# A change to a kernel

A Trainium2 kernel in raw Bass. Each change is traced through the code before it is run; then its result is given, and at the end why.

## The inputs

From the reference program:

~~~python
kernel_name = 'mk_adaln_attn_ffn_d1_seqx_r8_6bf23b'
~~~

The reference program's inputs, by name, type and shape:

~~~text
x: float32 [2, 512, 128]
cond_8: float32 [2, 8]
L0_cond_W_up: float32 [8, 256, 128]
L0_cond_b_up: float32 [8, 256]
L0_cond_W_gate: float32 [8, 256, 128]
L0_cond_b_gate: float32 [8, 256]
L0_cond_W_down: float32 [8, 128, 256]
L0_cond_b_down: float32 [8, 128]
L0_attn_Wq: float32 [128, 128]
L0_attn_bq: float32 [128]
L0_attn_Wk: float32 [128, 128]
L0_attn_bk: float32 [128]
L0_attn_Wv: float32 [128, 128]
L0_attn_bv: float32 [128]
L0_attn_Wo: float32 [128, 128]
L0_attn_bo: float32 [128]
L0_attn_conv_w: float32 [16, 16, 3]
L0_attn_conv_b: float32 [16]
L0_cond2_W_base: float32 [128, 128]
L0_cond2_b_base: float32 [128]
L0_cond2_As: float32 [8, 16, 128]
L0_cond2_Bs: float32 [8, 128, 16]
L0_ffn_wg: float32 [128, 8]
L0_ffn_w1: float32 [8, 128, 512]
L0_ffn_b1: float32 [8, 512]
L0_ffn_w2: float32 [8, 512, 128]
L0_ffn_b2: float32 [8, 128]
~~~

## The kernel

This version passes the check below. Parts that the changes do not touch are left out, as marked.

~~~python
import numpy as np
import concourse.bass as bass
from concourse import mybir
from contextlib import ExitStack
B, S, C = 2, 512, 128
H, DH, TAPS = 16, 8, 3
E, HE, HID = 8, 256, 512
T = B * S
NT = T // 128
QT = S // 128
G = 4
NG = H // G
U = G * QT
RING = 8
AHEAD = 4
TURN = 10
AT_PE = {(0, 10): 0, (0, 12): 3, (0, 14): 2, (1, 1): 6, (1, 3): 1, (1, 6): 7, (NG - 1, 10): 4, (NG - 1, 13): 5}
AT_ACT = {(0, 11): 0, (0, 14): 3, (0, 15): 2, (1, 7): 7, (NG - 1, 11): 4, (NG - 1, 14): 5}
AT_DVE = {(0, 13): 3, (1, 2): 6, (1, 4): 1, (1, 5): 7, (1, 6): 13, (1, 9): 8, (NG - 1, 10): 9, (NG - 1, 12): 10,
          (NG - 1, 14): 5}
CAP = T // E
VW = 32
NJ = HID // 128
BQ, BK, BO, BB, CW = 0, 1, 2, 3, 4
CB = CW + H * TAPS
B1 = CB + H
WG = B1 + E * NJ
LW = WG + E
BV = LW + B
NCOLS = BV + C
WU, EB = 0, HE
WGT = EB + 5
WD = WGT + HE
EW = WD + 2 * C
ID, TRI, IO8, IP, IOTA = 0, 128, 256, 264, 272
NCONST = IOTA + E * CAP
def build(nc, cond, wexp, xT, wqkvo, lora, cols, b2row, w1, w2, consts, out, swap):
    f32, f32r = mybir.dt.float32, mybir.dt.float32r
    u32 = mybir.dt.uint32
    ALU, ACT, AX = mybir.AluOpType, mybir.ActivationFunctionType, mybir.AxisListType
    with ExitStack() as ctx:
        def sb(name, shape, dt=f32):
            return ctx.enter_context(nc.sbuf_tensor(name, shape, dt))
        def sem(name):
            return ctx.enter_context(nc.semaphore(name))
        banks = [ctx.enter_context(nc.psum_tensor(n, [128, 512], f32))
                 for n in ("sc0", "sc1", "sc2", "sc3", "tp0", "tp1", "pvbank", "misc")]
        SC, TP, PV, MISC = banks[0:4], banks[4:6], banks[6], banks[7]
        FRONT = [banks[0:4], banks[4:8]]
# ... lines 50 to 73 left out
        RAW = sb("RAW", [128, S])
# ... lines 75 to 78 left out
        V = sb("V", [128, B, QT, H, DH])
# ... lines 80 to 91 left out
        PT = sb("PT", [128, 16 * S])
        rec = sb("rec", [128, QT, 2, G // 2])
        O = sb("O", [128, QT, C])
        OT = sb("OT", [128, S])
        q32 = [RAW, OT]
        x1T, zT = yT[:, 0, :], yT[:, 1, :]
        X1 = sb("X1", [128, NT, C])
        Zh = sb("Zh", [128, NT, C], f32r)
        Zl = sb("Zl", [128, NT, C], f32r)
        lg = sb("lg", [128, QT, E])
        es = sb("es", [128, QT, E])
# ... lines 103 to 108 left out
        SR = sb("SR", [128, T])
        D = sb("D", [128, NT, T], f32r)
        EOh, EOl = Zh, Zl
        flat = PT[:, :]
        half, cross_words = 8 * S, 4 * QT * 96
        PTA = flat[:, 0:half].rearrange("p (g k c) -> p g k c", g=G, k=QT)
        PTB = flat[:, half:half + 2 * cross_words].rearrange("p (w i k c) -> p w i k c", w=2, k=QT, i=4)
        PTC = flat[:, half + 2 * cross_words:16 * S].rearrange("p (w k c) -> p w k c", w=2, k=QT)
        staging = w2s[:, :, :, :].rearrange("p e j c -> p (e j c)")
        TB = staging[:, 0:2 * cross_words].rearrange("p (w i k c) -> p w i k c", w=2, k=QT, i=4)
        PTX = staging[:, cross_words:cross_words + 2048].rearrange("p (h k c) -> p h k c", h=2, k=QT)
        Ub = [[flat[:, (4 * b + i) * 512:(4 * b + i + 1) * 512] for i in range(2)] for b in range(B)]
        Tb = [[flat[:, (4 * b + 2 + i) * 512:(4 * b + 3 + i) * 512] for i in range(2)] for b in range(B)]
        Sb_ = [[flat[:, 4096 + (4 * b + i) * 512:4096 + (4 * b + i + 1) * 512] for i in range(2)] for b in range(B)]
        Hb = [[flat[:, 4096 + (4 * b + 2 + i) * 512:4096 + (4 * b + 3 + i) * 512] for i in range(2)] for b in range(B)]
        DT = flat[:, 0:1024]
        HT = [flat[:, 1024 + 512 * i:1536 + 512 * i].rearrange("p (j s) -> p j s", j=NJ) for i in range(2)]
        CT = flat[:, 2048:3072]
        OUT = flat[:, 3072:4096].rearrange("p (t m) -> p t m", t=NT)
        COMB = [[t[:, i, :] for t in (Qh, Ql, Kh, Kl) for i in range(2)],
                [D[:, e, 0:S] for e in range(E)]]
        EO = [ta, tc_]
        STAGE_BANK = [[MISC] * 8, [TP[0], SC[2], SC[3], TP[1], MISC, PV, SC[2], TP[0]]]
        names = """spare cond cmax cidx up0 up1 down0 down1 xt0 xt1 wq lora cols b2 w1 w2 cst outd
            hb bsc ones kpad vpad wefmm wefe
            mlp ut sm hm ymm yev qmm kmm vmm qev qhi qlo kev vev
            cw ac d kc hi lo sc mx ex tp tpx eva evx tb tm0 tm1 ts0 ts1 vst pv raw
            otr rcp on o2t ote wo x1 xtr xte zmm zte ztr zhi zlo lgm nl nla nr msk cum rt wfm wft wgm wge wpm wpe
            slt wze dg srm sre disp0 dsp dtea dted onr k0 kl0 eo hmm heva hevd eom eoh eol dt2
            cmb cte ftr fo""".split()
        s = {n: sem("s_" + n) for n in names}
        block = ctx.enter_context(nc.Block())
        def last_pair(b, g, u):
            return b == B - 1 and isinstance(g, int) and g == NG - 1 and u >= U // 2
        def by_blocks(b, g, u):
            return u % 8 in (0, 2, 4) and not last_pair(b, g, u)
        def by_pe(b, g, u):
            at = u % 8
            return 10 * (NG * b + g) + 5 * (u // 8) + (at // 2 if at % 2 == 0 or at < 7 or last_pair(b, g, u) else 4)
        def nth_blocks(b, g, u):
            return 6 * (NG * b + g) + 3 * (u // 8) + u % 8 // 2
        @block.sync
        def _(sp):
            sp.dma_start(condS[:, :], cond).then_inc(s["cond"], 16)
# ... lines 153 to 164 left out
            def cross(pair, w, gi):
                sp.wait_ge(s["tb"], 3 * pair + 3)
                sp.wait_ge(s["pv"], pair)
                sp.dma_start(swap[:, w, :, :], TB[:, w, :, :, :].rearrange("p i k c -> p i (k c)"))\
                    .then_inc(s[f"ts{w}"], 16)
                sp.wait_ge(s[f"ts{w}"], 16 * gi + 16)
                by_source = swap.rearrange("(i p) w j n -> p w j i n", i=4)
                for j in range(4):
                    sp.dma_start(PTB[32 * j:32 * j + 32, w, :, :, :].rearrange("p i k c -> p i (k c)"),
                                 by_source[:, w, j, :, :]).then_inc(s[f"tm{w}"], 16)
# ... lines 175 to 186 left out
        def _(pool):
# ... lines 188 to 194 left out
            def fetch_taps(hd, o, n):
                src = col[:, CW + TAPS * o:CW + TAPS * (o + 1)] if isinstance(o, int) else \
                    col[:, bass.ds(CW + TAPS * o, TAPS)]
                if not isinstance(hd, int) or hd > 1:
                    pool.wait_ge(s["d"], hd - 1)
                pool.tensor_copy(cwS[:, n, :], src).then_inc(s["cw"], 1)
            def low_half(hd, n):
                pool.wait_ge(s["cw"], hd + 2)
                pool.wait_ge(s["hi"], hd + 1)
                pool.tensor_tensor(Kl[:, n, :], kc[:, n, :], Kh[:, n, :].bitcast(f32), ALU.subtract)\
                    .then_inc(s["lo"], 1)
            def outer_taps(hd, b, n):
                pool.tensor_scalar(ta[:, :], Kp[:, b, 0:S], cwS[:, n, 0:1], 1.0, ALU.mult, ALU.mult)\
                    .then_inc(s["ac"], 1)
                pool.tensor_scalar(tc_[:, :], Kp[:, b, 2:S + 2], cwS[:, n, 2:3], 1.0, ALU.mult, ALU.mult)\
                    .then_inc(s["ac"], 1)
                pool.wait_ge(s["ac"], 2 * hd)
                if not isinstance(hd, int) or hd >= 2:
                    pool.wait_ge(s["kc"], hd - 1)
                pool.tensor_tensor(td[:, n, :], ta[:, :], tc_[:, :], ALU.add).then_inc(s["d"], 1)
# ... lines 215 to 226 left out
            def group(b, g):
                for j in range(G):
# ... lines 229 to 231 left out
                    if isinstance(g, int) and hd + 4 >= B * H:
# ... lines 233 to 236 left out
                        continue
                    fetch_taps(hd + 4, o - H if over else o, j % 2)
                    low_half(hd + 2, j % 2)
                    outer_taps(hd + 4, b + 1 if over else b, j % 2)
# ... lines 241 to 245 left out
        def _(act):
# ... lines 247 to 260 left out
            def y(b):
                act.wait_ge(s["ymm"], b + 1)
                act.activation(yT[:, b, :], FRONT[b][0][:, :], ACT.Identity, bias=we[:, b, EB + 4:EB + 5])\
                    .then_inc(s["yev"], 1)
            def keys(b):
                act.wait_ge(s["kmm"], b + 1)
                act.activation(Kp[:, b, 1:S + 1], FRONT[b][1][:, :], ACT.Identity, bias=col[:, BK:BK + 1])\
                    .then_inc(s["kev"], 1)
            def high_queries(b):
                act.wait_ge(s["qev"], b + 1)
                act.activation(Qh[:, b, :], q32[b][:, :], ACT.Copy).then_inc(s["qhi"], 1)
            def high_first(hd):
                act.wait_ge(s["kc"], hd + 1)
                act.activation(Kh[:, hd, :], kc[:, hd, :], ACT.Copy).then_inc(s["hi"], 1)
# ... lines 275 to 281 left out
            def high_half(hd, n):
                act.wait_ge(s["kc"], hd + 1)
                act.wait_ge(s["sc"], QT * (hd - 1))
                act.activation(Kh[:, n, :], kc[:, n, :], ACT.Copy).then_inc(s["hi"], 1)
            def exp(n, k):
                act.wait_ge(s["mx"], n + 2)
                act.activation(Pb[:, k, :], Pb[:, k, :], ACT.Exp, bias=nbias[:, k:k + 1], scale=-1.0)\
                    .then_inc(s["ex"], 1)
            def stage_values(b, g):
                act.wait_ge(s["pv"], 2 * (NG * b + g) + 1)
                src = V[:, b, :, bass.ds(G * g, G), :] if not isinstance(g, int) else \
                    V[:, b, :, G * g:G * g + G, :]
                act.activation(Vst[:, :, :, 0:DH], src, ACT.Copy).then_inc(s["vst"], 1)
            def after(b, k):
                tiles = slice(QT * b, QT * (b + 1))
                bank = STAGE_BANK[b][k]
                by_token = bank[:, :].rearrange("p (t m) -> p t m", t=QT)
                if k == 0:
                    act.wait_ge(s["o2t"], b + 1)
                    act.activation(OT[:, :], bank[:, :], ACT.Copy).then_inc(s["ote"], 1)
                elif k == 2:
                    act.wait_ge(s["zmm"], b + 1)
                    act.activation(zT, bank[:, :], ACT.Identity, bias=bz[:, b:b + 1]).then_inc(s["zte"], 1)
                elif k == 3:
                    act.wait_ge(s["nl"], b + 1)
                    act.activation(es[:, :, :], lg[:, :, :], ACT.Exp).then_inc(s["nla"], 1)
                elif k == 4:
                    act.wait_ge(s["xtr"], b + 1)
                    act.activation(X1[:, tiles, :], by_token, ACT.Copy).then_inc(s["xte"], 1)
                elif k == 5:
                    act.wait_ge(s["ztr"], b + 1)
                    act.activation(Zh[:, tiles, :], by_token, ACT.Copy).then_inc(s["zhi"], 1)
                elif k == 7:
                    act.wait_ge(s["srm"], b + 1)
                    act.activation(SR[:, S * b:S * (b + 1)], bank[:, :], ACT.Copy).then_inc(s["sre"], 1)
            def unit(b, g, u):
                n = U * (NG * b + g) + u
                hd = H * b + G * g + u // QT
                if b == 1 and isinstance(g, int) and (g, u) in AT_ACT:
                    after(0, AT_ACT[g, u])
                if u % 2 == 1 or u % 8 == 6 and not last_pair(b, g, u):
                    nth = by_pe(b, g, u)
                    bank = TP[1 if last_pair(b, g, u) else by_pe(0, 0, u) % 2]
                    half_tile = u % QT // 2
                    dst = PTA[:, u // QT % G, :, half_tile * 128:(half_tile + 1) * 128] if u % 2 else \
                        PTC[:, u // 8, :, :]
                    act.wait_ge(s["tp"], nth + 2)
                    act.activation(dst, bank[:, :].rearrange("p (k q) -> p k q", k=QT), ACT.Copy)\
                        .then_inc(s["eva"], 1)
                if not isinstance(g, int) or n + AHEAD < U * NG * B:
                    exp(n + AHEAD, (u + AHEAD) % RING)
                if u % QT == 3 and (not isinstance(g, int) or hd + 3 < B * H):
                    high_half(hd + 3, (u // QT + 1) % 2)
                if u == 9:
                    stage_values(b, g)
            for k in range(AHEAD):
                exp(k, k)
            high_half(2, 0)
            for u in range(TURN):
                if u == 2:
                    high_queries(1)
                elif u == 9:
                    act.wait_ge(s["vev"], B)
                    act.wait_ge(s["vpad"], 2)
                unit(0, 0, u)
            act.wait_ge(s["ones"], 1)
            act.wait_ge(s["cst"], 16)
            act.activation(ones_r[:, :], ones[:, :], ACT.Copy).then_inc(s["onr"], 1)
            act.activation(tri_r[:, :], cst[:, TRI:TRI + 128], ACT.Copy).then_inc(s["onr"], 1)
            with act.Fori(0, NG - 1) as g:
                for u in range(TURN, U + TURN):
                    unit(0, g + u // U, u % U)
            for u in range(TURN, U):
                unit(0, NG - 1, u)
            for u in range(NG * U):
                unit(1, u // U, u % U)
            for k in (0, 2, 3, 4, 5):
                after(1, k)
            act.wait_ge(s["dsp"], 1)
            act.activation(DT[:, 0:512], SC[0][:, :], ACT.Copy).then_inc(s["dtea"], 1)
            def hidden(e):
                act.wait_ge(s["hmm"], e + 1)
                if e >= 2:
                    act.wait_ge(s["eom"], e - 1)
                for j in range(NJ):
                    act.activation(HT[0][:, j, :], SC[2][:, j * 128:(j + 1) * 128], ACT.Relu,
                                   bias=col[:, B1 + NJ * e + j:B1 + NJ * e + j + 1]).then_inc(s["heva"], 1)
            after(1, 7)
            hidden(0)
            for e in range(E):
                if e % 2 == 1 and e + 1 < E:
                    hidden(e + 1)
                act.wait_ge(s["eo"], e + 1)
                act.activation(EOh[:, e, :], EO[e % 2][:, 0:C], ACT.Copy).then_inc(s["eoh"], 1)
            for i in range(NT // 2):
                act.wait_ge(s["cmb"], 1 + i // 2)
                act.activation(CT[:, i * 256:(i + 1) * 256], (PV, MISC)[i // 2][:, i % 2 * 256:(i % 2 + 1) * 256],
                               ACT.Copy).then_inc(s["cte"], 1)
        @block.vector
        def _(dve):
            dve.memset(nbias[:, 0:1], 0.0)
            dve.memset(nbias[:, 1:2], 0.0).then_inc(s["raw"], 1)
            dve.memset(nbias[:, 2:3], 0.0).then_inc(s["mx"], 1)
            dve.memset(nbias[:, 3:4], 0.0).then_inc(s["on"], 1)
            dve.memset(spare[:, 0:2], 0.0).then_inc(s["spare"], 1)
            dve.wait_ge(s["cond"], 16)
            for b in range(B):
                dve.max(cmax[:, 8 * b:8 * b + 8], condS[:, E * b:E * b + E]).then_inc(s["cmax"], 1)
            for b in range(B):
                dve.wait_ge(s["cmax"], b + 1)
# ... lines 392 to 398 left out
            for b in range(B):
                dve.wait_ge(s[f"up{b}"], 16)
                dve.tensor_scalar(hb[:, b, :], we[:, b, EB:EB + 2], 0.5, None, ALU.mult).then_inc(s["hb"], 1)
                dve.wait_ge(s["wefmm"], B)
                dve.tensor_tensor(weff[:, b, :], MISC[:, b * C:(b + 1) * C], lo_w[:, 2, :], ALU.add)\
                    .then_inc(s["wefe"], 1)
            def middle_tap(hd, b, o, n):
                at = CW + TAPS * o + 1
                w = col[:, at:at + 1] if isinstance(o, int) else col[:, bass.ds(at, 1)]
                dve.wait_ge(s["d"], hd)
                if not isinstance(hd, int) or hd > 2:
                    dve.wait_ge(s["lo"], hd - 2)
                elif hd == 2:
                    dve.wait_ge(s["kl0"], 1)
                dve.scalar_tensor_tensor(kc[:, n, :], Kp[:, b, 1:S + 1], w, td[:, n, :], ALU.mult, ALU.add)\
                    .then_inc(s["kc"], 1)
# ... lines 415 to 424 left out
            def queries(b):
                dve.wait_ge(s["qmm"], b + 1)
                dve.tensor_scalar(q32[b][:, :], FRONT[b][2][:, :], col[:, BQ:BQ + 1], -float(DH) ** -0.5,
                                  ALU.add, ALU.mult).then_inc(s["qev"], 1)
            def low_queries(b):
                dve.wait_ge(s["qhi"], b + 1)
                dve.tensor_tensor(Ql[:, b, :], q32[b][:, :], Qh[:, b, :].bitcast(f32), ALU.subtract)\
                    .then_inc(s["qlo"], 1)
            def values(b):
                dve.wait_ge(s["vmm"], b + 1)
                bv = col[:, BV:BV + C].rearrange("p (a c) -> p a c", a=1).broadcast_to([128, QT, C])
                dve.tensor_tensor(V[:, b, :, :, :].rearrange("p k h d -> p k (h d)"),
                                  FRONT[b][3][:, :].rearrange("p (k c) -> p k c", k=QT), bv, ALU.add)\
                    .then_inc(s["vev"], 1)
            def first_head():
                dve.wait_ge(s["kev"], 1)
                dve.wait_ge(s["kpad"], 2 * B)
                dve.tensor_scalar(kw[:, :], Kp[:, 0, 0:S], col[:, CW:CW + 1], None, ALU.mult).then_inc(s["k0"], 1)
                queries(0)
                dve.wait_ge(s["k0"], 1)
                dve.scalar_tensor_tensor(kv[:, :], Kp[:, 0, 2:S + 2], col[:, CW + 2:CW + 3], kw[:, :],
                                         ALU.mult, ALU.add).then_inc(s["k0"], 1)
                dve.wait_ge(s["k0"], 2)
                dve.scalar_tensor_tensor(kc[:, 0, :], Kp[:, 0, 1:S + 1], col[:, CW + 1:CW + 2], kv[:, :],
                                         ALU.mult, ALU.add).then_inc(s["kc"], 1)
# ... lines 450 to 455 left out
            def maximum(n, k, o):
                cb = col[:, CB + o:CB + o + 1] if isinstance(o, int) else col[:, bass.ds(CB + o, 1)]
                dve.wait_ge(s["sc"], n + 1)
                dve.tensor_scalar(Pb[:, k, :], SC[k % 4][:, :], cb, None, ALU.subtract, ALU.min,
                                  accum_out=nbias[:, k:k + 1]).then_inc(s["mx"], 1)
            def raw_out(b, g):
                dve.wait_ge(s["pv"], 2 * (NG * b + g) + 1)
                dve.wait_ge(s["otr"], NG * b + g)
                dve.tensor_copy(RAW[:, :], PV[:, :]).then_inc(s["raw"], 1)
            def normalise(b, g):
                dve.wait_ge(s["otr"], NG * b + g + 1)
                t = MISC[:, :].rearrange("p (i t j w) -> p t i j w", i=2, t=QT, j=2)
                dve.reciprocal(rec[:, :, :, :], t[:, :, :, :, DH]).then_inc(s["rcp"], 1)
                dve.wait_ge(s["rcp"], NG * b + g)
                if isinstance(g, int):
                    at = (g - 1) % NG * G * DH
                    dst = O[:, :, at:at + G * DH]
                else:
                    dst = O[:, :, bass.ds(G * DH * (g - 1), G * DH)]
                for i in range(2):
# ... lines 476 to 478 left out
            def over_experts(a):
                return a.rearrange("p (t a) -> p t a", a=1).broadcast_to([128, QT, E])
            io8 = cst[:, IO8:IO8 + E].rearrange("p (a e) -> p a e", a=1).broadcast_to([128, QT, E])
            lmax, ssum, gmax, idx, pos, s1 = (r1[:, i, :] for i in range(6))
            def after(b, k):
                tiles = slice(QT * b, QT * (b + 1))
                bank = MISC if k > 7 else STAGE_BANK[b][k]
                n = [9 * b + {6: 4, 13: 7}.get(k, 0)]
                def step(ins):
                    n[0] += 1
                    ins.then_inc(s["nr"], 1)
                    dve.wait_ge(s["nr"], n[0])
                if k == 1:
                    dve.wait_ge(s["wo"], b + 1)
                    dve.scalar_tensor_tensor(x1T, bank[:, :], col[:, BO:BO + 1], xTs[:, S * b:S * (b + 1)],
                                             ALU.add, ALU.add).then_inc(s["x1"], 1)
                elif k == 5:
                    dve.wait_ge(s["zhi"], b + 1)
                    dve.tensor_tensor(Zl[:, tiles, :], bank[:, :].rearrange("p (t m) -> p t m", t=QT),
                                      Zh[:, tiles, :].bitcast(f32), ALU.subtract).then_inc(s["zlo"], 1)
                elif k == 3:
                    L = bank[:, 0:QT * E].rearrange("p (t e) -> p t e", e=E)
                    dve.wait_ge(s["lgm"], b + 1)
                    step(dve.tensor_reduce(lmax, L, AX.X, ALU.max))
                    step(dve.tensor_tensor(eq[:, :, :], L, over_experts(lmax), ALU.is_equal))
                    step(dve.scalar_tensor_tensor(eq[:, :, :], eq[:, :, :], -float(E), io8, ALU.mult, ALU.add))
                    step(dve.tensor_reduce(idx, eq[:, :, :], AX.X, ALU.min))
                    dve.scalar_tensor_tensor(mask[:, tiles, :], io8, -float(E), over_experts(idx),
                                             ALU.add, ALU.is_equal).then_inc(s["msk"], 1)
                    dve.tensor_tensor(lg[:, :, :], L, over_experts(lmax), ALU.subtract).then_inc(s["nl"], 1)
                elif k == 6:
                    dve.wait_ge(s["cum"], b + 1)
                    cum = bank[:, 64:64 + QT * E].rearrange("p (t e) -> p t e", e=E)
                    step(dve.tensor_tensor(eq[:, :, :], cum, mask[:, tiles, :].bitcast(f32), ALU.mult))
                    step(dve.tensor_reduce(pos, eq[:, :, :], AX.X, ALU.add))
                    step(dve.scalar_tensor_tensor(s1, idx, float(CAP), pos, ALU.mult, ALU.add))
                    dve.scalar_tensor_tensor(slot[:, tiles], pos, float(CAP), s1, ALU.is_le, ALU.mult)\
                        .then_inc(s["slt"], 1)
                elif k == 13:
                    dve.wait_ge(s["nla"], b + 1)
                    step(dve.tensor_reduce(ssum, es[:, :, :], AX.X, ALU.add))
                    step(dve.reciprocal(gmax, ssum))
                    dve.scalar_tensor_tensor(gval[:, tiles], pos, float(CAP), gmax, ALU.is_le, ALU.mult)\
                        .then_inc(s["rt"], 1)
                elif k == 7:
                    dve.wait_ge(s["slt"], b + 1)
                    per_token = slot[:, tiles].rearrange("p (q a) -> p q a", a=1).broadcast_to([128, QT, 128])
                    dve.tensor_tensor(diag[:, :, :], ident.rearrange("p (a c) -> p a c", a=1)
                                      .broadcast_to([128, QT, 128]), per_token, ALU.mult).then_inc(s["dg"], 1)
                elif k in (8, 9, 10, 11):
                    t = QT * b + k - 8
                    dve.wait_ge(s["slt"], b + 1)
                    dve.tensor_scalar(D[:, t, :], cst[:, IOTA:IOTA + T], slot[:, t:t + 1], None, ALU.is_equal)\
                        .then_inc(s["disp0"], 1)
            def weights(k):
                at = MISC[:, B * C + B:B * C + B + B * E].rearrange("p (b e) -> p b e", e=E)
                if k == 0:
                    dve.wait_ge(s["wfm"], 1)
                    dve.tensor_copy(weffT[:, :, :], MISC[:, 0:B * C].rearrange("p (b m) -> p b m", b=B))\
                        .then_inc(s["wft"], 1)
                elif k == 1:
                    dve.wait_ge(s["wgm"], 1)
                    dve.tensor_copy(wz[:, :, :], MISC[:, 0:B * C].rearrange("p (b m) -> p b m", b=B))\
                        .then_inc(s["wze"], 1)
                    dve.tensor_scalar(bz[:, :], MISC[:, B * C:B * C + B], col[:, BB:BB + 1], None, ALU.add)\
                        .then_inc(s["wze"], 1)
                    dve.tensor_copy(weffg, at).then_inc(s["wge"], 1)
                    dve.wait_ge(s["wze"], 2)
                    for b in range(B):
                        dve.tensor_scalar(bzg[:, b, :], col[:, WG:WG + E], bz[:, b:b + 1], None, ALU.mult)\
                            .then_inc(s["wge"], 1)
                else:
                    dve.wait_ge(s["wpm"], 1)
                    dve.tensor_copy(wzg, at).then_inc(s["wpe"], 1)
            def unit(b, g, u):
                n = U * (NG * b + g) + u
                m, j = u + AHEAD, u // QT
                if not (isinstance(g, int) and b + g == 0):
                    if u == 8:
                        raw_out(b, g)
                    elif u == 9:
                        normalise(b, g)
                if b == 1 and isinstance(g, int) and (g, u) in AT_DVE:
                    after(0, AT_DVE[g, u])
                if not isinstance(g, int) or n + AHEAD < U * NG * B:
                    over = isinstance(g, int) and G * g + m // QT >= H
                    if not isinstance(g, int) or n >= 4:
                        gone = (b, g, u - 4) if u >= 4 else (b, g - 1, u + U - 4)
                        if by_blocks(*gone):
                            dve.wait_ge(s["tb"], nth_blocks(*gone) + 1)
                        elif last_pair(*gone) and u % 2 == 0:
                            dve.wait_ge(s["tpx"], (u - 4 - U // 2) // 2 + 1)
                        else:
                            dve.wait_ge(s["tp"], by_pe(*gone) + 2)
                    maximum(n + AHEAD, m % RING, G * g + m // QT - (H if over else 0))
                half_tile, w = u % QT // 2, u // (2 * QT)
                if last_pair(b, g, u) and u % 2 == 0:
                    dve.wait_ge(s["tpx"], (u - U // 2) // 2 + 1)
                    if u == U // 2:
                        dve.wait_ge(s["ts1"], 16 * (B * NG - 1))
                    dve.tensor_copy(PTX[:, j % 2, :, half_tile * 128:(half_tile + 1) * 128],
                                    TP[0][:, :].rearrange("p (k q) -> p k q", k=QT))\
                        .then_inc(s["evx"], 1)
                elif by_blocks(b, g, u):
                    if u % (2 * QT) == 0 and (not isinstance(g, int) or b + g > 0):
                        dve.wait_ge(s[f"ts{w}"], 16 * (NG * b + g))
                    dve.wait_ge(s["ex"], n + 2)
                    at = 64 * (j % 2) + 32 * half_tile
                    dve.transpose(TB[:, w, :, :, at:at + 32].rearrange("p i k c -> p k i c"),
                                  Pb[:, u % RING, :].rearrange("p (k i c) -> p k i c", i=4, c=32)).then_inc(s["tb"], 1)
                if u % QT == 2 and (not isinstance(g, int) or H * b + G * g + j + 3 < B * H):
                    over = isinstance(g, int) and G * g + j + 3 >= H
                    middle_tap(H * b + G * g + j + 3, b + 1 if over else b,
                               G * g + j + 3 - (H if over else 0), (j + 1) % 2)
            for k in range(AHEAD):
                maximum(k, k, 0)
# ... lines 595 to 608 left out
                    unit(0, g + u // U, u % U)
            for u in range(TURN, 2 * U):
                unit(0, NG - 2 + u // U, u % U)
            dve.wait_ge(s["cst"], 16)
            for u in range(NG * U):
                unit(1, u // U, u % U)
            def spread(e, b):
                dve.tensor_scalar(COMB[b][e], SR[:, S * b:S * (b + 1)], cst[:, IP + e:IP + e + 1],
                                  None, ALU.is_equal).then_inc(s["dt2"], 1)
            dve.wait_ge(s["pv"], 4 * NG + 1)
            dve.wait_ge(s["otr"], B * NG)
            dve.tensor_copy(RAW[:, 0:384], PV[:, 0:384]).then_inc(s["raw"], 1)
            dve.wait_ge(s["pv"], 4 * NG + 2)
            dve.tensor_copy(RAW[:, 384:512], SC[3][:, 0:128]).then_inc(s["raw"], 1)
            dve.wait_ge(s["sre"], 1)
            spread(0, 0)
            spread(1, 0)
            normalise(1, NG)
            after(0, 11)
            for e in range(2, 6):
                spread(e, 0)
            for k in (3, 1, 5, 6, 8, 9, 10, 11, 7, 13):
                after(1, k)
            spread(6, 0)
            spread(7, 0)
            dve.wait_ge(s["dsp"], 2)
            dve.tensor_copy(DT[:, 512:1024], SC[1][:, :]).then_inc(s["dted"], 1)
            dve.wait_ge(s["b2"], 16)
            for e in range(E):
                if e % 2 == 0:
                    dve.wait_ge(s["hmm"], e + 2)
                    if e >= 2:
                        dve.wait_ge(s["eom"], e)
                    for j in range(NJ):
                        at = B1 + NJ * (e + 1) + j
                        dve.tensor_scalar(HT[1][:, j, :], SC[3][:, j * 128:(j + 1) * 128],
                                          col[:, at:at + 1], 0.0, ALU.add, ALU.max).then_inc(s["hevd"], 1)
                if e == 0:
                    dve.wait_ge(s["sre"], 2)
                spread(e, 1)
                dve.wait_ge(s["eom"], e + 1)
                if e >= 2:
                    dve.wait_ge(s["eoh"], e - 1)
                    dve.wait_ge(s["eol"], e - 1)
                dve.tensor_tensor(EO[e % 2][:, 0:C], TP[e % 2][:, 0:C], b2s[:, e * C:(e + 1) * C], ALU.add)\
                    .then_inc(s["eo"], 1)
                dve.wait_ge(s["eoh"], e + 1)
                dve.tensor_tensor(EOl[:, e, :], EO[e % 2][:, 0:C], EOh[:, e, :].bitcast(f32), ALU.subtract)\
                    .then_inc(s["eol"], 1)
            for t in range(NT):
                dve.wait_ge(s["ftr"], t // 2 + 1)
                dve.scalar_tensor_tensor(OUT[:, t, :], SC[t // 2][:, t % 2 * 128:(t % 2 + 1) * 128],
                                         gval[:, t:t + 1], X1[:, t, :], ALU.mult, ALU.add).then_inc(s["fo"], 1)
        @block.tensor
        def _(pe):
            def keep_busy(bank, n):
                for _ in range(n):
                    pe.matmul(bank[:, 0:128], ones[:, :], ones[:, :], start=True, stop=True)
            pe.wait_ge(s["ones"], 1)
            keep_busy(SC[0], 10)
            pe.wait_ge(s["lora"], 16)
            for b in range(B):
                pe.wait_ge(s["bsc"], b + 1)
                pe.matmul(MISC[:, b * C:(b + 1) * C], lo_w[:, 0, :], bs[:, b, :], start=True, stop=True)\
                    .then_inc(s["wefmm"], 1)
            for b in range(B):
# ... lines 675 to 685 left out
            def gated(b):
                pe.wait_ge(s["ut"], 4 * b + 2)
                for i in range(2):
                    pe.wait_ge(s["hm"], 2 * b + i + 1)
                    mm = pe.matmul(FRONT[b][0][:, :], we[:, b, WD + i * C:WD + (i + 1) * C], Hb[b][i],
                                   start=(i == 0), stop=(i == 1))
                mm.then_inc(s["ymm"], 1)
            def project(b):
                bank = FRONT[b]
                pe.wait_ge(s["yev"], b + 1)
                pe.matmul(bank[1][:, :], wq[:, 1, :], yT[:, b, :], start=True, stop=True).then_inc(s["kmm"], 1)
                pe.matmul(bank[2][:, :], wq[:, 0, :], yT[:, b, :], start=True, stop=True).then_inc(s["qmm"], 1)
                for k in range(QT):
                    mm = pe.matmul(bank[3][:, k * 128:(k + 1) * 128], yT[:, b, k * 128:(k + 1) * 128], wq[:, 2, :],
                                   start=True, stop=True)
                mm.then_inc(s["vmm"], 1)
# ... lines 702 to 705 left out
            def scores(n, hd, b, u):
                k, q = u % 4, u % QT
                qh, ql = Qh[:, b, q * 128:(q + 1) * 128], Ql[:, b, q * 128:(q + 1) * 128]
                h2 = (u // QT) % 2
                if q == 0:
                    pe.wait_ge(s["hi"], hd + 1)
                    pe.wait_ge(s["lo"], hd)
                pe.wait_ge(s["mx"], n - 2)
                pe.matmul(SC[k][:, :], ql, Kh[:, h2, :], start=True, stop=False)
                pe.matmul(SC[k][:, :], qh, Kl[:, h2, :], start=False, stop=False)
                pe.matmul(SC[k][:, :], qh, Kh[:, h2, :], start=False, stop=True).then_inc(s["sc"], 1)
            def outputs(pair, w, gi):
                pe.wait_ge(s["eva"], 5 * pair + 6)
# ... lines 719 to 722 left out
                for k in range(QT):
                    for f in range(2):
                        for i in range(2):
                            at = 32 * (2 * f + i)
                            bank, v = PV[at:at + VW, 256 * w:256 * w + 256], Vst[:, k, 2 * w + i, :]
                            ends = dict(start=(k == 0), stop=(k == QT - 1))
                            if f:
                                mm = pe.matmul(bank, v, PTA[:, 2 * w + i, k, :], **ends)
                            elif i == 0:
                                pe.matmul(bank, v, PTB[:, w, :, k, 0:64].rearrange("p i (t c) -> p t i c", t=2), **ends)
                            else:
                                t = k // 2
                                for kk in (2 * k % QT, 2 * k % QT + 1):
                                    x = PTC[:, w, kk, :] if t else PTB[:, w, :, kk, 64:96]
                                    pe.matmul(bank[:, 128 * t:128 * t + 128], Vst[:, kk, 2 * w + i, :], x,
                                              start=(kk == 0), stop=(kk == QT - 1))
                mm.then_inc(s["pv"], 1)
            def last_outputs(l):
                bank = (PV[:, 256:384], SC[3][:, 0:128])[l]
                pe.wait_ge(s["evx"], 3 + l)
                pe.wait_ge(s["eva"], 10 * B * NG - 1 + l)
                for k in range(QT):
                    for f in range(2):
                        for i in range(2):
                            at = 32 * (2 * f + i)
                            x = (PTX[:, i, k], PTA[:, 2 + i, k])[f][:, 128 * l:128 * l + 128]
                            mm = pe.matmul(bank[at:at + VW, :], Vst[:, k, 2 + i, :], x,
                                           start=(k == 0), stop=(k == QT - 1))
                mm.then_inc(s["pv"], 1)
            def turn(bank, src, name):
                for q in range(QT):
                    mm = pe.transpose(bank[:, q * 128:(q + 1) * 128], src(q), ident)
                mm.then_inc(s[name], 1)
            def by_token(b, g):
                pe.wait_ge(s["on"], 2 * (NG * b + g) - 1)
                if b and not isinstance(g, int):
                    pe.wait_ge(s["sre"], 1)
                elif b:
                    pe.wait_ge(s["sre" if g else "wze"], 1 if g else 2)
                pe.wait_ge(s["vev"], B)
                pe.wait_ge(s["raw"], NG * b + g + 1)
                turn(MISC, lambda j: RAW[:, j * 128:(j + 1) * 128], "otr")
            def project_x(b):
                if b == 0:
                    pe.wait_ge(s["ote"], b + 1)
                pe.matmul(STAGE_BANK[b][2][:, :], weff[:, b, :], xTs[:, S * b:S * (b + 1)], start=True, stop=False)
            def gate_inputs(b):
                bank = STAGE_BANK[b][3]
                if b == 0:
                    pe.wait_ge(s["on"], 2 * NG + 1)
                    pe.wait_ge(s["wge"], B + 1)
                    pe.wait_ge(s["wpe"], 1)
                pe.matmul(bank[:, 0:QT * E].rearrange("p (t e) -> p t e", e=E), ones[:, :],
                          bzg[:, b:b + 1, :].broadcast_to([128, QT, E]), start=True, stop=False)
                for q in range(QT):
                    pe.matmul(bank[:, q * E:(q + 1) * E], xTs[:, S * b + q * 128:S * b + (q + 1) * 128],
                              weffg[:, b, :], start=False, stop=False)
            def earlier_tiles(at):
                for p in range(QT):
                    pe.matmul(at, ones_r[:, :], mask[:, p:p + 1, :].broadcast_to([128, QT, E]),
                              start=(p == 0), stop=False)
            def weights(k):
                at = MISC[:, B * C + B:B * C + B + B * E].rearrange("p (b e) -> p b e", e=E)
                if k == 0:
                    pe.wait_ge(s["vev"], B)
                    for i in range(B):
                        mm = pe.transpose(MISC[:, i * C:(i + 1) * C], weff[:, i, :], ident)
                    mm.then_inc(s["wfm"], 1)
                elif k == 1:
                    pe.wait_ge(s["wft"], 1)
                    for i in range(B):
                        pe.matmul(MISC[:, i * C:(i + 1) * C], wq[:, 4, :], weff[:, i, :], start=True, stop=True)
                        pe.matmul(MISC[:, B * C + i:B * C + i + 1], weff[:, i, :], col[:, BO:BO + 1],
                                  start=True, stop=True)
                        mm = pe.matmul(at[:, i, :], weffT[:, i, :], col[:, WG:WG + E], start=True, stop=True)
                    mm.then_inc(s["wgm"], 1)
                else:
                    pe.wait_ge(s["wge"], B + 1)
                    for i in range(B):
                        mm = pe.matmul(at[:, i, :], wq[:, 4, :], weffg[:, i, :], start=True, stop=True)
                    mm.then_inc(s["wpm"], 1)
            def after(b, k):
                bank = MISC if k > 7 else STAGE_BANK[b][k]
                if k == 0:
                    pe.wait_ge(s["on"], 2 * NG * (b + 1) + 1)
                    turn(bank, lambda q: O[:, q, :], "o2t")
                elif k == 1:
                    if b == 0:
                        pe.wait_ge(s["slt"], 1)
                    pe.wait_ge(s["ote"], b + 1)
                    pe.matmul(bank[:, :], wq[:, 3, :], OT[:, :], start=True, stop=True).then_inc(s["wo"], 1)
                elif k == 2:
                    if b == 0:
                        pe.wait_ge(s["nl"], 1)
                        project_x(b)
                    pe.wait_ge(s["ote"], b + 1)
                    pe.wait_ge(s["wze"], 2)
                    pe.matmul(bank[:, :], wz[:, b, :], OT[:, :], start=False, stop=True).then_inc(s["zmm"], 1)
                elif k == 3:
                    pe.wait_ge(s["ote"], b + 1)
                    if b == 0:
                        gate_inputs(b)
                    for q in range(QT):
                        mm = pe.matmul(bank[:, q * E:(q + 1) * E], OT[:, q * 128:(q + 1) * 128], wzg[:, b, :],
                                       start=False, stop=(q == QT - 1))
                    mm.then_inc(s["lgm"], 1)
                elif k == 4:
                    pe.wait_ge(s["x1"], b + 1)
                    if b == 0:
                        pe.wait_ge(s["on"], 2 * (2 * NG - 1) + 1)
                    turn(bank, lambda q: x1T[:, q * 128:(q + 1) * 128], "xtr")
                elif k == 5:
                    if b == 0:
                        pe.wait_ge(s["xte"], 1)
                    pe.wait_ge(s["zte"], b + 1)
                    turn(bank, lambda q: zT[:, q * 128:(q + 1) * 128], "ztr")
                elif k == 6:
                    at = bank[:, 64:64 + QT * E].rearrange("p (t e) -> p t e", e=E)
                    pe.wait_ge(s["zte"], b + 1)
                    if b == 0:
                        pe.wait_ge(s["onr"], 2)
                    else:
                        earlier_tiles(at)
                    pe.wait_ge(s["msk"], b + 1)
                    mm = pe.matmul(at, tri_r[:, :], mask[:, QT * b:QT * (b + 1), :], start=(b == 0), stop=False)
                    for p in range(QT * b, QT * (b + 1) - 1):
                        first = p + 1 - QT * b
                        mm = pe.matmul(at[:, first:, :], ones_r[:, :],
                                       mask[:, p:p + 1, :].broadcast_to([128, QT - first, E]),
                                       start=False, stop=(p == QT * (b + 1) - 2))
                    mm.then_inc(s["cum"], 1)
                elif k == 7:
                    pe.wait_ge(s["dg"], b + 1)
                    pe.wait_ge(s["x1"], b + 1)
                    pe.matmul(bank[:, :], ones_r[:, :], diag[:, :, :], start=True, stop=True).then_inc(s["srm"], 1)
            def unit(b, g, u):
                gi = NG * b + g
                n, m = U * gi + u, u + AHEAD
                if not isinstance(g, int) or n + AHEAD < U * NG * B:
                    over = isinstance(g, int) and G * g + m // QT >= H
                    scores(n + AHEAD, H * b + G * g + m // QT, b + 1 if over else b, m)
                if not by_blocks(b, g, u):
                    pe.wait_ge(s["ex"], n + 2)
                    nth = by_pe(b, g, u)
                    if last_pair(b, g, u):
                        bank = TP[u % 2]
                        if u % 2 == 0 and u > U // 2:
                            pe.wait_ge(s["evx"], (u - U // 2) // 2)
                        else:
                            pe.wait_ge(s["eva"], nth + 1)
                    else:
                        bank = TP[by_pe(0, 0, u) % 2]
                        if not isinstance(g, int) or nth > 0:
                            pe.wait_ge(s["eva"], nth)
                    for k in range(QT):
                        mm = pe.transpose(bank[:, k * 128:(k + 1) * 128],
                                          Pb[:, u % RING, k * 128:(k + 1) * 128], ident)
                    mm.then_inc(s["tpx" if last_pair(b, g, u) and u % 2 == 0 else "tp"], 1)
                if u == U // 2 - 1 and not (isinstance(g, int) and b + g == 0):
                    outputs(2 * gi - 1, 1, gi - 1)
                elif u == U - 1:
                    outputs(2 * gi, 0, gi)
                if u == 8 and not (isinstance(g, int) and b + g == 0):
                    by_token(b, g)
                if b == 1 and isinstance(g, int) and (g, u) in AT_PE:
                    after(0, AT_PE[g, u])
            pe.wait_ge(s["qhi"], 1)
            pe.wait_ge(s["qlo"], 1)
            pe.wait_ge(s["hi"], 1)
            pe.wait_ge(s["kl0"], 1)
            for k in range(AHEAD):
                if k == AHEAD - 1:
                    pe.wait_ge(s["vev"], 1)
                qh, ql = Qh[:, 0, k * 128:(k + 1) * 128], Ql[:, 0, k * 128:(k + 1) * 128]
                pe.matmul(SC[k][:, :], ql, Kh[:, 0, :], start=True, stop=False)
                pe.matmul(SC[k][:, :], qh, Kl[:, 0, :], start=False, stop=False)
                pe.matmul(SC[k][:, :], qh, Kh[:, 0, :], start=False, stop=True).then_inc(s["sc"], 1)
            pe.wait_ge(s["cst"], 16)
            pe.transpose(TP[0][:, 0:128], ones[:, :], ident).then_inc(s["tp"], 1)
            pe.transpose(TP[0][:, 128:256], ones[:, :], ident).then_inc(s["pv"], 1)
            pe.transpose(TP[0][:, 256:384], ones[:, :], ident).then_inc(s["otr"], 1)
            pe.wait_ge(s["kev"], B)
            for u in range(TURN):
                unit(0, 0, u)
                if u in (5, 7, 9):
                    weights((u - 5) // 2)
            pe.wait_ge(s["qev"], B)
            with pe.Fori(0, NG - 1) as g:
                for u in range(TURN, U + TURN):
                    unit(0, g + u // U, u % U)
            pe.wait_ge(s["qhi"], B)
            pe.wait_ge(s["qlo"], B)
            for u in range(TURN, U):
                unit(0, NG - 1, u)
            for u in range(NG * U):
                unit(1, u // U, u % U)
            last_outputs(0)
            def dispatch(t, h):
                pe.wait_ge(s["disp0"], t + 1)
                pe.matmul(SC[h][:, :], Zl[:, t, :], D[:, t, 512 * h:512 * (h + 1)], start=(t == 0), stop=False)
                mm = pe.matmul(SC[h][:, :], Zh[:, t, :], D[:, t, 512 * h:512 * (h + 1)],
                               start=False, stop=(t == NT - 1))
                if t == NT - 1:
                    mm.then_inc(s["dsp"], 1)
            pe.wait_ge(s["mx"], U * NG * B + 1)
            pe.wait_ge(s["zlo"], 1)
            dispatch(0, 0)
            dispatch(0, 1)
            last_outputs(1)
            pe.wait_ge(s["on"], 2 * B * NG - 1)
            for i in range(QT):
                pe.wait_ge(s["raw"], B * NG + (1 if i < QT - 1 else 2))
                mm = pe.transpose(MISC[:, i * 128:(i + 1) * 128], RAW[:, i * 128:(i + 1) * 128], ident)
            mm.then_inc(s["otr"], 1)
            dispatch(1, 0)
            dispatch(1, 1)
            after(1, 0)
            project_x(1)
            gate_inputs(1)
            for k in (3, 2, 1, 4, 5):
                after(1, k)
            dispatch(2, 0)
            dispatch(2, 1)
            keep_busy(TP[0], 4)
            after(1, 6)
            dispatch(3, 0)
            dispatch(3, 1)
            keep_busy(TP[0], 3)
            for t in range(QT, NT):
                for h in range(2):
                    dispatch(t, h)
            after(1, 7)
            def up(e):
                pe.wait_ge(s["dtea" if e < E // 2 else "dted"], 1)
                if e >= 2:
                    pe.wait_ge(s[("heva", "hevd")[e % 2]], NJ * (e // 2))
                for j in range(NJ):
                    mm = pe.matmul(SC[2 + e % 2][:, j * 128:(j + 1) * 128], w1s[:, e, j * 128:(j + 1) * 128],
                                   DT[:, e * CAP:(e + 1) * CAP], start=True, stop=True)
                mm.then_inc(s["hmm"], 1)
            def down(e):
                if e >= 2:
                    pe.wait_ge(s["eol"], e - 1)
                bank = TP[e % 2][:, 0:C]
                for j in range(NJ):
                    pe.wait_ge(s[("heva", "hevd")[e % 2]], NJ * (e // 2) + j + 1)
                    mm = pe.matmul(bank, HT[e % 2][:, j, :], w2s[:, e, j, :], start=(j == 0), stop=(j == NJ - 1))
                mm.then_inc(s["eom"], 1)
            def combine(e):
                pe.wait_ge(s["eol"], e + 1)
                pe.wait_ge(s["dt2"], E + e + 1)
                for b, bank in enumerate((PV, MISC)):
                    m = COMB[b][e]
                    pe.matmul(bank[:, :], EOl[:, e, :], m, start=(e == 0), stop=False)
                    mm = pe.matmul(bank[:, :], EOh[:, e, :], m, start=False, stop=(e == E - 1))
                    if e == E - 1:
                        mm.then_inc(s["cmb"], 1)
            pe.wait_ge(s["w1"], 16)
            pe.wait_ge(s["w2"], 16)
            up(0)
            up(1)
            pe.wait_ge(s["sre"], B)
            for e in range(E):
                down(e)
                if e + 2 < E:
                    up(e + 2)
                if e:
                    combine(e - 1)
            combine(E - 1)
            for i in range(NT // 2):
                pe.wait_ge(s["cte"], i + 1)
                for t in range(2 * i, 2 * i + 2):
                    mm = pe.transpose(SC[i][:, t % 2 * 128:(t % 2 + 1) * 128], CT[:, t * 128:(t + 1) * 128], ident)
                mm.then_inc(s["ftr"], 1)
def kernel(**a):
    import concourse.bacc as bacc
    from concourse.bass_utils import run_bass_kernel_spmd
    a = {k: np.asarray(v) for k, v in a.items()}
    f = np.float32
    p = "L0_cond_"
    parts = [a[p + "W_up"].transpose(0, 2, 1),
             a[p + "b_up"].reshape(E, 2, 128).transpose(0, 2, 1),
             a[p + "b_gate"].reshape(E, 2, 128).transpose(0, 2, 1),
# ... lines 1006 to 1035 left out
    arrays = {"in_" + k: np.ascontiguousarray(v) for k, v in arrays.items()}
    nc = bacc.Bacc("TRN2", target_bir_lowering=False, num_devices=1)
    args = [nc.dram_tensor(k, v.shape, mybir.dt.from_np(v.dtype), kind="ExternalInput").ap()
            for k, v in arrays.items()]
    out = nc.dram_tensor("out", (T, C), mybir.dt.float32, kind="ExternalOutput").ap()
    swap = nc.dram_tensor("swap", (128, 2, 4, 384), mybir.dt.float32, kind="Internal").ap()
# ... lines 1042 to 1045 left out
~~~

## The check

Each version is built for the chip and then run in the instruction-level simulator with its race detector on. The run must end, and the outputs must be finite and agree with the reference within bounds. A version can fail by a data race, a semaphore race, a deadlock, NaN or inf, wrong values, a read of memory that it has not written, or a refusal by the build. The simulator fills memory that was never written with NaN and refuses most reads of bytes that still belong to an earlier tile.

## Change 1, to the kernel above

~~~diff
--- before.py
+++ after.py
@@ -128,7 +128,7 @@
         COMB = [[t[:, i, :] for t in (Qh, Ql, Kh, Kl) for i in range(2)],
                 [D[:, e, 0:S] for e in range(E)]]
         EO = [ta, tc_]
-        STAGE_BANK = [[MISC] * 8, [TP[0], SC[2], SC[3], TP[1], MISC, PV, SC[2], TP[0]]]
+        STAGE_BANK = [[MISC] * 8, [TP[0], TP[1], SC[3], TP[1], MISC, PV, MISC, SC[0]]]
         names = """spare cond cmax cidx up0 up1 down0 down1 xt0 xt1 wq lora cols b2 w1 w2 cst outd
             hb bsc ones kpad vpad wefmm wefe
             mlp ut sm hm ymm yev qmm kmm vmm qev qhi qlo kev vev
@@ -355,7 +355,7 @@
                 unit(0, NG - 1, u)
             for u in range(NG * U):
                 unit(1, u // U, u % U)
-            for k in (0, 2, 3, 4, 5):
+            for k in (0, 2, 3, 5):
                 after(1, k)
             act.wait_ge(s["dsp"], 1)
             act.activation(DT[:, 0:512], SC[0][:, :], ACT.Copy).then_inc(s["dtea"], 1)
@@ -366,8 +366,9 @@
                 for j in range(NJ):
                     act.activation(HT[0][:, j, :], SC[2][:, j * 128:(j + 1) * 128], ACT.Relu,
                                    bias=col[:, B1 + NJ * e + j:B1 + NJ * e + j + 1]).then_inc(s["heva"], 1)
+            hidden(0)
             after(1, 7)
-            hidden(0)
+            after(1, 4)
             for e in range(E):
                 if e % 2 == 1 and e + 1 < E:
                     hidden(e + 1)
@@ -627,12 +628,14 @@
             after(0, 11)
             for e in range(2, 6):
                 spread(e, 0)
-            for k in (3, 1, 5, 6, 8, 9, 10, 11, 7, 13):
+            for k in (3, 6, 8, 5, 9, 10, 11):
+                after(1, k)
+            dve.wait_ge(s["dsp"], 2)
+            dve.tensor_copy(DT[:, 512:1024], SC[1][:, :]).then_inc(s["dted"], 1)
+            for k in (1, 7, 13):
                 after(1, k)
             spread(6, 0)
             spread(7, 0)
-            dve.wait_ge(s["dsp"], 2)
-            dve.tensor_copy(DT[:, 512:1024], SC[1][:, :]).then_inc(s["dted"], 1)
             dve.wait_ge(s["b2"], 16)
             for e in range(E):
                 if e % 2 == 0:
@@ -838,8 +841,8 @@
                     turn(bank, lambda q: zT[:, q * 128:(q + 1) * 128], "ztr")
                 elif k == 6:
                     at = bank[:, 64:64 + QT * E].rearrange("p (t e) -> p t e", e=E)
-                    pe.wait_ge(s["zte"], b + 1)
                     if b == 0:
+                        pe.wait_ge(s["zte"], 1)
                         pe.wait_ge(s["onr"], 2)
                     else:
                         earlier_tiles(at)
@@ -929,29 +932,28 @@
             dispatch(0, 0)
             dispatch(0, 1)
             last_outputs(1)
+            gate_inputs(1)
             pe.wait_ge(s["on"], 2 * B * NG - 1)
             for i in range(QT):
                 pe.wait_ge(s["raw"], B * NG + (1 if i < QT - 1 else 2))
                 mm = pe.transpose(MISC[:, i * 128:(i + 1) * 128], RAW[:, i * 128:(i + 1) * 128], ident)
             mm.then_inc(s["otr"], 1)
+            project_x(1)
+            after(1, 0)
             dispatch(1, 0)
+            after(1, 3)
+            after(1, 2)
             dispatch(1, 1)
-            after(1, 0)
-            project_x(1)
-            gate_inputs(1)
-            for k in (3, 2, 1, 4, 5):
-                after(1, k)
+            after(1, 6)
             dispatch(2, 0)
+            after(1, 5)
             dispatch(2, 1)
-            keep_busy(TP[0], 4)
-            after(1, 6)
             dispatch(3, 0)
             dispatch(3, 1)
-            keep_busy(TP[0], 3)
+            after(1, 1)
             for t in range(QT, NT):
                 for h in range(2):
                     dispatch(t, h)
-            after(1, 7)
             def up(e):
                 pe.wait_ge(s["dtea" if e < E // 2 else "dted"], 1)
                 if e >= 2:
@@ -981,7 +983,8 @@
             pe.wait_ge(s["w2"], 16)
             up(0)
             up(1)
-            pe.wait_ge(s["sre"], B)
+            after(1, 7)
+            after(1, 4)
             for e in range(E):
                 down(e)
                 if e + 2 < E:
~~~

### Trace

1. Hunks in order:
 - `STAGE_BANK[1]` becomes k0 TP0, k1 TP1 (was SC2), k2 SC3, k3 TP1, k4 MISC, k5 PV, k6 MISC (was SC2), k7 SC0 (was TP0).
 - ACT: the tail does (0,2,3,5), then the DT copy, `hidden(0)`, `after(1,7)`, `after(1,4)`.
 - DVE: the tail does (3,6,8,5,9,10,11), then the `dsp` wait and DT copy, then (1,7,13), then the spreads.
 - PE `after` k=6: the `zte` wait now applies only for b=0.
 - PE tail: `gate_inputs(1)` is early; stages are interleaved with dispatches; both `keep_busy` calls go; `after(1,1)` precedes the t=4..7 dispatches.
 - PE: `sre >= B` goes; `after(1,7)` and `after(1,4)` follow `up(1)`.

2. Is TP1 free for the early `gate_inputs(1)`? For b=1 it has no wait. `last_outputs(1)` just before waits `eva >= 10*8-1+1 = 80`. Fifteen half-groups give 5 each and the last gives 4, which is 79. `outputs` waits for 5*pair+6, so one more increment comes from an unprinted place, making 80. The last ACT read of TP[1] is therefore over, and `evx >= 4` frees TP0 likewise. Closed.

3. Does `project_x(1)` overwrite SC3[:,0:128] before DVE copies it to RAW? `raw` runs 1 initially, 8 after seven `raw_out`, 9 and 10 in the tail. The RAW transpose for i=3 waits `raw >= 8+2 = 10`, incremented by the SC3 copy. That precedes `project_x(1)` on PE. Between it and `after(1,2)` only TP0, SC0 and TP1 are written, so the group in SC3 stays intact.

4. MISC for k=6: `earlier_tiles(at)` opens with start=True over columns 64..95. The previous user is the RAW transpose, read by `normalise(1, NG)`. `after(1,0)` waits `on >= 17`: one initial plus eight calls of two, consistent with the 15 used before it. The increments of `normalise` are partly left out, but the constants agree. The dropped `zte` wait protects nothing in MISC, mask or tri_r. `onr >= 2` was met at b=0.

5. `nr` counting: b=1 base 9; k=3 takes four steps to 13, k=6 starts at 13 and reaches 16, k=13 starts at 16 and reaches 18. The order 3, 6, 13 is kept. Fine.

6. The new user of TP1 is k=1. Can PE `after(1,1)` overwrite logits still being read? DVE k=3 reads L=TP1 in `lmax`, in `eq`, and last in `dve.tensor_tensor(lg[:, :, :], L, over_experts(lmax), ALU.subtract).then_inc(s["nl"], 1)`, which comes after the `msk` increment. PE `after(1,1)` has for b=1 only `pe.wait_ge(s["ote"], b + 1)`. Earlier PE waits after the logits:
 - `msk >= 2` in `after(1,6)` is incremented before the `lg` read.
 - `zte >= 2` in `after(1,5)` comes from ACT k=2, before ACT k=3 waits on `nl`.
 - `disp0 >= 3` and `>= 4` come from b=0 tiles, done before DVE k=3.
 
 None covers `nl` = 2. The matmul writing all 512 columns of TP1 and the DVE read of TP1 have no order between them. Distance in time is large, with several dispatches between, yet no semaphore carries it. In the previous layout k=1 was in SC2, so the question did not arise.

7. DVE now does k=8 before k=5. What does `dispatch(4, 0)` rely on? It is `pe.wait_ge(s["disp0"], t + 1)` = 5, then `pe.matmul(SC[h], Zl[:, t, :], D[:, t, ...])`. The `disp0` values: b=0 tiles give 1..4, the fourth from `after(0, 11)`. The fifth is from `after(1, 8)`. Zl[:,4:8,:] is written in DVE `after(1,5)`, incrementing `zlo` to 2. Formerly k=5 stood before k=8, but a queue order alone is replaced here by the reverse: `disp0` = 5 fires first, `zlo` = 2 afterwards.

8. Is there another wait on PE for it? The only one is `pe.wait_ge(s["zlo"], 1)` before `dispatch(0, 0)`, which covers b=0. From `after(1,5)` to `dispatch(4,0)` PE meets `disp0 >= 3`, `disp0 >= 4`, `ote >= 2`, `disp0 >= 5`. The Zh tiles, written by ACT `after(1,5)` with `zhi`, are not waited for by PE either: DVE waits for `zhi >= 2` in k=5, after raising `disp0` to 5. So `dispatch(4,0)` and `dispatch(4,1)` read Zl[:,4,:] and Zh[:,4,:] unordered with both writers. `dispatch(5, ...)` waits for 6, raised by k=9 after k=5. DVE k=9 waits only on `slt`, so even that rests on DVE finishing k=5 before k=9.

9. Timing: PE issues `after(1,5)`, then six matmuls of three dispatches and `after(1,1)`, while ACT copies PV and DVE subtracts. DVE k=8 may finish before or after `ztr`. If PE were early, those Zl bytes would be never-written; if late, the numbers would be right. Either way the pair is unordered.

10. SC0 for k=7: `up(0)` waits `dtea >= 1`, the only read of SC0, so `after(1,7)` may write. ACT reads it at `srm` 2; `ftr` into SC0 is much later, after `cte`. Closed.

11. MISC for k=4: DVE reads `cum` in k=6 and PE waits `x1 >= 2` (DVE k=1, past k=6's steps). ACT reads it before its `eoh` work, and `combine(0)` waits `eol >= 1`, which follows `eoh` = 1. Closed.

12. Deadlock: DVE holds k=1,7,13 behind `dsp >= 2`; PE reaches dispatches 4..7 without x1, dg or rt. ACT `hidden(0)` needs `hmm` 1 from `up(0)`, whose `dtea` ACT gives first. PE `after(1,7)` needs DVE k=7, reached after `wo` and `dsp`. `up(1)` has no wait on hidden work. No cycle. Removing `sre >= B` is harmless: TP0 no longer carries k=7, and `combine` waits on `dt2`.

13. Weighing: no build refusal, bank overflow or cycle appears. Two unordered pairs stand: the Zl/Zh tile 4 reads against `zhi`/`zlo` = 2, the stronger, and the TP1 overwrite against the `lg` read. The forecast is a data race, with a read of an unwritten Zl as the less likely first report.

Verdict before the run: it fails with a data race (chance of passing: 6 in 100).

### Result

The version failed with a data race.

~~~text
PsumBankConflict: PSUM bank conflict (core 0): PE WRITE(tp1) and the earlier DVE READ(tp1) both use PSUM bank 5, partitions 0-31, and nothing orders them: the earlier instruction is DVE instruction #313 and engine PE is only synchronized with DVE instructions through #312.
Prior Instruction I-1944 : DVE TensorTensor out=[dt.float32@lg_set:[[32, 128], [1, 32]]] in=[dt.float32@tp1_set:[[512, 128], [1, 32]], dt.float32@r1_set:[[28, 128], [1, 4], [0, 8]]] op=AluOpType.subtract  update:S[s_nl]++1
Current Instruction I-3507 :  PE Matmult wait:S[s_ote]>=2 out=[dt.float32@tp1_set:[[512, 128], [1, 512]]] in=[dt.float32@OT_set:[[512, 128], [1, 512]], dt.float32@wq_set+384:[[640, 128], [1, 128]]] start_tensor_calc=True stop_tensor_calc=True tile_size=(128, 128) tile_position=(0, 0)  update:S[s_wo]++1
~~~

## Trying a fix

Step 6 found it: I-1944 is the DVE `lg` subtract raising `s_nl`, instruction #313, with PE synchronized through #312, and I-3507 is `after(1,1)` overwriting `tp1`. PE needs `nl` = 2 there. The unordered `Zl`/`Zh` reads of steps 7 and 8 need `zlo` = 2.

~~~diff
--- before.py
+++ after.py
@@ -813,4 +813,6 @@
                     if b == 0:
                         pe.wait_ge(s["slt"], 1)
+                    else:
+                        pe.wait_ge(s["nl"], 2)
                     pe.wait_ge(s["ote"], b + 1)
                     pe.matmul(bank[:, :], wq[:, 3, :], OT[:, :], start=True, stop=True).then_inc(s["wo"], 1)
@@ -952,4 +954,5 @@
             dispatch(3, 1)
             after(1, 1)
+            pe.wait_ge(s["zlo"], 2)
             for t in range(QT, NT):
                 for h in range(2):
~~~

`nl` = 2 follows the last logits read of TP1. `zlo` = 2 follows both the `Zl` write and, through DVE's wait for `zhi`, the `Zh` write. Both values are final counts, and their producers need only earlier PE stages, so no cycle appears: `lgm` precedes `after(1,1)` and `ztr` precedes dispatch 4. The later reuses of MISC, SC0 and TP1 recount as ordered. Left-out queue lines remain the main risk. Chance of passing: 87 in 100.

The patched version passed the check.

The run confirms that the patched version passes the check; the patched version was not run on a chip. Both waits cure their faults: each names the increment raised at or after the last unordered access, and `zlo` = 2 covers `Zh` through DVE's wait for `zhi`. No run tested the `zlo` hunk alone, so its need rests on the code. PE may now be held at `after(1,1)` and before the dispatch of tile 4; no part of the change is undone. The printed code shows no further place to mend.

## Why change 1 failed

The rule, in the message and in the Trainium skill's PSUM page, is that a PE write and a DVE read of one bank and quadrant must be ordered. Before the change stage 1 wrote SC2. The next TP1 writer after the logits was `down(1)`, which waits for `hevd`, raised by DVE after its stage 3.

On a chip an overlap raises `PSUM_COLLISION` and gives wrong reads, and a matmul ahead of the read replaces the logits. Several dispatches lie between, so how often it would strike is not run.

The trace in hindsight. The forecast was right, and step 6 decided it. Step 13 calls the Zl/Zh pair "the stronger", but PE issues `after(1,1)` before `dispatch(4,0)`, so TP1 is met first, as the message shows. The other counts recompute: `eva` 79 plus 1, `nr` 13, 16, 18, `on` 17, `raw` 10. Steps 2 and 4 lean on left-out lines, for the extra `eva` increment and for `normalise`. The second fault, steps 7 and 8, follows from the code; the message does not show it. The patched version does not have it, since PE waits for `zlo` = 2 ahead of the loop over tiles 4 to 7.

To carry over. When a PSUM stage is moved to another bank, find the last read of that bank's previous contents and check that the new write is ordered after it, by a wait on an increment at that read or on a later compute instruction or drain of the same engine, or by a chain of waits that starts there; a semaphore raised one instruction earlier does not cover it. When stages on one queue are reordered, recheck each wait that relied on the old order, as `disp0` did for `Zl`.
